# A change to a kernel

A Trainium2 kernel in raw Bass. Each change is traced through the code before it is run; then its result is given, and at the end why.

## The inputs

From the reference program:

~~~python
kernel_name = 'mk_decoder_postln_d1_seqx_r2_c735e5'
~~~

The reference program's inputs, by name, type and shape:

~~~text
x: float32 [16, 224, 512]
ctx_1024: float32 [16, 750, 512]
L0_attn_Wq: float32 [32, 32]
L0_attn_Wk: float32 [32, 32]
L0_attn_Wv: float32 [32, 32]
L0_attn_Wu: float32 [512, 512]
L0_attn_bu: float32 [512]
L0_xattn_Wq: float32 [512, 512]
L0_xattn_bq: float32 [512]
L0_xattn_Wk: float32 [512, 512]
L0_xattn_bk: float32 [512]
L0_xattn_Wv: float32 [512, 512]
L0_xattn_bv: float32 [512]
L0_ffn_wf: float32 [512, 512]
L0_ffn_uf: float32 [512, 512]
L0_ffn_bf: float32 [512]
L0_ffn_wi: float32 [512, 512]
L0_ffn_ui: float32 [512, 512]
L0_ffn_bi: float32 [512]
L0_ffn_wc: float32 [512, 512]
L0_ffn_uc: float32 [512, 512]
L0_ffn_bc: float32 [512]
L0_ffn_wo: float32 [512, 512]
L0_ffn_uo: float32 [512, 512]
L0_ffn_bo: float32 [512]
L0_ffn_in_c: float32 [512]
~~~

## The kernel

This version passes the check below. Parts that the changes do not touch are left out, as marked.

~~~python
from contextlib import ExitStack
import numpy as np
import concourse.bass as bass
from concourse import mybir
F32 = mybir.dt.float32
F32R = mybir.dt.float32r
BF16 = mybir.dt.bfloat16
ALU = mybir.AluOpType
ACT = mybir.ActivationFunctionType
AX = mybir.AxisListType
B, T, D = 16, 224, 512
H, C = 16, 32
TC = 2
R = T // TC
KC = D // 128
TX = 750
XC, XR = 6, 125
XH = TX // 2
G = 4
NG = H // G
NEG = -1.0e30
EPS = 1e-5
def wait(eng, sem, value):
    if not (isinstance(value, int) and value <= 0):
        eng.wait_ge(sem, value)
def within(n, end):
    return not isinstance(n, int) or 0 <= n < end
def self_attention(nc, io, x1):
    with ExitStack() as ctx:
        def sb(name, shape, dt=F32):
            return ctx.enter_context(nc.sbuf_tensor("a_" + name, shape, dt))
        def sem(name):
            return ctx.enter_context(nc.semaphore("a_" + name))
        identity = sb("identity", [128, 128])
        identity_b = sb("identity_b", [R, R], BF16)
        mask = sb("mask", [R, G, R], BF16)
        wq3 = sb("wq3", [C, 3, C])
        wk3 = sb("wk3", [C, 3, C])
        a_f = sb("a_f", [3 * C, 3 * C])
        a_stack = sb("a_stack", [3 * C, 3 * C], F32R)
        wv_diag = sb("wv_diag", [128, 128])
# ... lines 42 to 48 stand in the diff
        v_hi = sb("v_hi", [R, 2, TC, 128], F32R)
        v_lo = sb("v_lo", [R, 2, TC, 128], F32R)
        zs = sb("zs", [3 * C, 2, G, T], F32R)
        nmax = sb("nmax", [R, 2, TC, G])
        rsum = sb("rsum", [R, 2, TC, G])
        rinv = sb("rinv", [R, 2, TC, G])
        p0 = sb("p0", [R, 2, G, R])
        p1 = sb("p1", [R, 2, G, T])
        pt0_hi = sb("pt0_hi", [R, 2, G, T], F32R)
# ... lines 58 to 67 stand in the diff
        veps = sb("veps", [R, TC, 1])
        mhalf = sb("mhalf", [R, TC, 1])
        rstd = sb("rstd", [R, TC, 1])
        xn = sb("xn", [R, TC, D])
        ps_s = ctx.enter_context(nc.psum_tensor("a_ps_s", [128, 3, 512], F32))
        ps_t = ctx.enter_context(nc.psum_tensor("a_ps_t", [128, 3, 512], F32))
        ps_y = ctx.enter_context(nc.psum_tensor("a_ps_y", [128, 2, 512], F32))
        const_ready = sem("const_ready")
        w_in = sem("w_in")
        diag_in = sem("diag_in")
        bu_in = sem("bu_in")
        prep_id = sem("prep_id")
        prep_mm = sem("prep_mm")
        prep_act = sem("prep_act")
        prep_dve = sem("prep_dve")
        xs_in = [sem(f"xs_in{i}") for i in range(NG)]
        v_in = [sem(f"v_in{i}") for i in range(NG)]
        res_in = sem("res_in")
# ... lines 86 to 91 left out
        zl_done = sem("zl_done")
# ... lines 93 to 97 left out
        t_done = sem("t_done")
        pth_done = sem("pth_done")
        ptl_done = sem("ptl_done")
        pv_done = sem("pv_done")
# ... lines 102 to 108 stand in the diff
        veps_done = sem("veps_done")
        rstd_done = sem("rstd_done")
        xn_done = sem("xn_done")
        stored = sem("stored")
        STEPS = B * NG
        block = ctx.enter_context(nc.Block())
        @block.sync
        def _(sp):
# ... lines 117 to 120 left out
            sp.wait_ge(const_ready, 1)
            for g in range(G):
                sp.dma_start(wv_diag[C * g:C * g + C, C * g:C * g + C], io["wv"]).then_inc(diag_in, 16)
            sp.dma_start(bu_all[:], io["bu"].rearrange("(a d) -> a d", a=1).to_broadcast((R, D))).then_inc(bu_in, 16)
            def loads(b, g):
                n = NG * b + g
                wait(sp, xl_done, n - 3)
                for j in range(3):
                    sp.dma_start(xs_raw[C * j:C * j + C, g, :, :],
                                 io["xt"][b, :, G * g:G * g + G, :]).then_inc(xs_in[g], 16)
                if g >= 2:
# ... lines 132 to 147 stand in the diff
                sp.dma_start(x1[b].rearrange("(c p) d -> p c d", p=R), xn[:]).then_inc(stored, 16)
            for b in range(3):
                for g in range(NG):
                    loads(b, g)
            with sp.Fori(3, B) as b:
                for g in range(NG):
# ... lines 154 to 159 stand in the diff
            sp.wait_ge(stored, 16 * B)
        @block.tensor
        def _(pe):
            pe.wait_ge(const_ready, 5)
            pe.wait_ge(w_in, 7 * 16)
            pe.wait_ge(diag_in, 4 * 16)
            pe.matmul(ps_y[0:3 * C, 0, 0:3 * C], wq3[:, :, :], wk3[:, :, :], start=True, stop=True).then_inc(prep_mm, 1)
            for k in range(KC):
                if k >= 2:
                    pe.wait_ge(prep_dve, k)
                pe.matmul(ps_s[:, k % 2, :], wv_diag[:], wu_raw[:, k, :], start=True, stop=True).then_inc(prep_mm, 1)
            def z(n, g):
                if not within(n, STEPS):
                    return
                wait(pe, xl_done, n + 1)
                for half in range(2):
                    wait(pe, zl_done, 2 * (n - 1) + half + 1)
                    wait(pe, yl_done, 2 * (n - 5) + half + 1)
                    pe.matmul(ps_y[0:3 * C, half, 0:2 * T], a_stack[:], xs[:, g, 2 * half:2 * half + 2, :],
                              start=True, stop=True).then_inc(z_done, 1)
            def s(n, g):
                if not within(n, STEPS):
                    return
                wait(pe, zl_done, 2 * (n + 1))
# ... lines 184 to 197 left out
            def t(n, g):
                if not within(n, STEPS):
                    return
                wait(pe, norm_done, 2 * (n + 1))
                for half in range(2):
                    wait(pe, ptl_done, 3 * (n - 1) + half + 1)
                    for h in (2 * half, 2 * half + 1):
                        at = (h % 2) * T
                        pe.transpose(ps_t[0:R, half, at:at + R], p0[:, g % 2, h, :], identity[0:R, 0:R])
                        mm = pe.transpose(ps_t[0:R, half, at + R:at + T], p1[:, g % 2, h, 0:R], identity[0:R, 0:R])
                    mm.then_inc(t_done, 1)
                wait(pe, ptl_done, 3 * n)
                for h in range(G):
                    mm = pe.transpose(ps_t[0:R, 2, h * R:h * R + R], p1[:, g % 2, h, R:T], identity[0:R, 0:R])
                mm.then_inc(t_done, 1)
            def pv(n, g, b):
                if not within(n, STEPS):
                    return
                wait(pe, ptl_done, 3 * (n + 1))
                wait(pe, vl_done, n + 1)
                last_z = min(n + 4, STEPS - 1) if isinstance(n, int) else n + 4
# ... lines 219 to 226 stand in the diff
                                  start=(i == 0), stop=False, skip_group_check=True)
                        later = ps_y[:, half, 0:2 * T].rearrange("p (h t) -> p h t", h=2)[:, :, R:T]
# ... lines 229 to 266 stand in the diff
            act.activation(a_f[:], ps_y[0:3 * C, 0, 0:3 * C], ACT.Copy, scale=float(D) ** -0.5).then_inc(prep_act, 1)
            act.wait_ge(prep_act, 1)
            act.activation(a_stack[:], a_f[:], ACT.Copy).then_inc(prep_act, 1)
# ... lines 270 to 275 stand in the diff
                wait(act, t_done, 3 * (n - 1))
                for bank in banks:
                    wait(act, max_done, 3 * n + bank + 1)
                    c = 0 if bank == 0 else 1
                    for h in range(G) if bank == 0 else (2 * bank - 2, 2 * bank - 1):
                        src = ps_s[0:R, 0, h * R:h * R + R] if c == 0 else ps_s[0:R, bank, (h % 2) * T:(h % 2) * T + T]
                        e = act.activation((p1 if c else p0)[:, g % 2, h, :], src, ACT.Exp, bias=nmax[:, g % 2, c, h:h + 1],
                                           accum_out=rsum[:, g % 2, c, h:h + 1])
                    e.then_inc(exp_done, 1)
            def pth(n, g):
                if not within(n, STEPS):
                    return
                wait(act, pv_done, 2 * (n - 1))
                for half in range(2):
                    wait(act, t_done, 3 * n + half + 1)
# ... lines 291 to 305 stand in the diff
                    return
                wait(act, s_done, 3 * (n - 1))
                for half in range(2):
                    wait(act, z_done, 2 * n + half + 1)
# ... lines 310 to 332 stand in the diff
            dve.tensor_tensor(a_stack[2 * C:3 * C, :], a_f[2 * C:3 * C, :], a_stack[2 * C:3 * C, :], ALU.subtract).then_inc(prep_dve, 1)
# ... lines 334 to 339 stand in the diff
                wait(dve, xs_in[g], 48 * (b + 1))
                wait(dve, s_done, 3 * (n - 3))
                dve.tensor_copy(xs[:, g, :, :], xs_raw[:, g, :, :]).then_inc(xh_done, 1)
            def vh(n, g, b):
                if not within(n, STEPS):
# ... lines 345 to 348 left out
            def smax(n, g, banks):
                if not within(n, STEPS):
# ... lines 351 to 359 left out
            def inverse(n, g):
                if not within(n, STEPS):
# ... lines 362 to 365 left out
            def ptl(n, g, banks):
                if not within(n, STEPS):
                    return
                for bank in banks:
                    wait(dve, pth_done, 3 * n + bank + 1)
                    if bank < 2:
                        hi, lo = (pt[:, g % 2, 2 * bank:2 * bank + 2, :] for pt in (pt0_hi, pt0_lo))
                        src = ps_t[0:R, bank, 0:2 * T]
                    else:
# ... lines 375 to 387 stand in the diff
                    return
                for half in range(2):
# ... lines 390 to 402 stand in the diff
                for c in range(TC):
                    wait(dve, r_done, TC * b + c + 1)
                    dve.bn_stats(stats[:, c, :], r[:, c, :]).then_inc(stats_done, 1)
                for c in range(TC):
                    dve.wait_ge(prep_act, 1)
                    wait(dve, stats_done, TC * b + c + 1)
                    dve.bn_aggr(mv[:, c, :], stats[:, c, :]).then_inc(mv_done, 1)
                wait(dve, mv_done, TC * (b + 1))
                dve.tensor_scalar(veps[:, :, 0], mv[:, :, 1], EPS, None, ALU.add).then_inc(veps_done, 1)
            def norm(b):
# ... lines 413 to 416 left out
                for c in range(TC):
                    dve.tensor_scalar(xn[:, c, :], r[:, c, :], mv[:, c, 0:1], rstd[:, c, :], ALU.subtract, ALU.mult)\
                       .then_inc(xn_done, 1)
            xh(0, 0, 0)
            xh(1, 1, 0)
# ... lines 422 to 428 stand in the diff
                    smax(n, g, (0,))
                    ptl(n - 2, (g - 2) % NG, (0,))
                    smax(n, g, (1, 2))
# ... lines 432 to 452 stand in the diff
            pool.memset(wv_diag[:], 0.0).then_inc(const_ready, 1)
            pool.memset(identity[:], 1.0).then_inc(const_ready, 1)
            pool.memset(mask[:], 0.0).then_inc(const_ready, 1)
            pool.memset(mhalf[:], -0.5).then_inc(const_ready, 1)
            pool.wait_ge(const_ready, 4)
            pool.affine_select(out=identity[:], in_=identity[:], compare_op=ALU.is_equal, fill=0.0, base=0,
                               pattern=[[-1, 128]], channel_multiplier=1).then_inc(prep_id, 1)
            pool.affine_select(out=mask[:], in_=mask[:], compare_op=ALU.is_ge, fill=NEG, base=0,
# ... lines 461 to 467 stand in the diff
                wait(pool, xh_done, n + 1)
                wait(pool, norm_done, 2 * (n - 3))
                wait(pool, vl_done, n - 5)
                low = xs[C:2 * C, g, :, :]
                pool.tensor_tensor(low, xs_raw[C:2 * C, g, :, :], low, ALU.subtract).then_inc(xl_done, 1)
            def vl(n, g):
                if not within(n, STEPS):
                    return
                wait(pool, vh_done, n + 1)
                wait(pool, xl_done, min(n + 6, STEPS) if isinstance(n, int) else n + 6)
                wait(pool, pv_done, 2 * (n - 1))
                pool.tensor_tensor(v_lo[:, g % 2, :, :], v_raw[:, g, :, :], v_hi[:, g % 2, :, :], ALU.subtract)\
                    .then_inc(vl_done, 1)
            def normalise(n, g):
                if not within(n, STEPS):
                    return
                wait(pool, rinv_done, n + 1)
                wait(pool, xl_done, min(n + 4, STEPS) if isinstance(n, int) else n + 4)
# ... lines 486 to 499 stand in the diff
                wait(pool, veps_done, b + 1)
                wait(pool, xn_done, TC * b)
                pool.tensor_tensor(rstd[:], veps[:], mhalf[:], ALU.pow).then_inc(rstd_done, 1)
                wait(pool, rstd_done, b + 1)
            xl(0, 0)
            xl(1, 1)
            xl(2, 2)
            def steps(b):
# ... lines 508 to 519 stand in the diff
                steps(b)
            steps(B - 1)
            steps(B)
            power(B - 1)
def split_weights(nc, name, plan):
    with ExitStack() as ctx:
# ... lines 526 to 531 left out
        def _(sp):
            for i, (dram, _, _) in enumerate(plan):
# ... lines 534 to 536 left out
        def _(act):
            for i, (_, hi, _) in enumerate(plan):
                act.wait_ge(landed[i % 2], 16 * (i // 2 + 1))
                act.activation(hi[:], raw[i % 2][:], ACT.Copy).then_inc(rounded, 1)
        @block.vector
        def _(dve):
            for i, (_, hi, lo) in enumerate(plan):
                dve.wait_ge(rounded, i + 1)
                dve.tensor_tensor(lo[:], raw[i % 2][:], hi[:], ALU.subtract).then_inc(split, 1)
def cross_attention(nc, io, x1, x2):
    with ExitStack() as ctx:
        def sb(name, shape, dt=F32):
            return ctx.enter_context(nc.sbuf_tensor("x_" + name, shape, dt))
        def sem(name):
            return ctx.enter_context(nc.semaphore("x_" + name))
        identity = sb("identity", [128, 128])
# ... lines 553 to 562 left out
        weight_products(nc, io, identity, m_hi, m_lo, zbias, kbias, qk_bias, bv_all, mhalf)
# ... lines 564 to 594 left out
        ps_s = ctx.enter_context(nc.psum_tensor("x_ps_s", [128, 4, 512], F32))
        ps_g = ctx.enter_context(nc.psum_tensor("x_ps_g", [128, 2, 512], F32))
        ps_h = ctx.enter_context(nc.psum_tensor("x_ps_h", [128, 2, 512], F32))
# ... lines 598 to 627 left out
        r_done = sem("r_done")
# ... lines 629 to 632 left out
        xn_done = sem("xn_done")
# ... lines 634 to 638 left out
        def _(sp):
# ... lines 640 to 648 left out
            def store(b):
                sp.wait_ge(xn_done, TC * (b + 1))
# ... lines 651 to 653 left out
            with sp.Fori(2, B) as b:
# ... lines 655 to 660 left out
        def _(pe):
            pe.wait_ge(pad_done, 2)
            def x1_turn(b):
                wait(pe, x1_in, 16 * (b + 1))
                wait(pe, otl_done, b - 1)
                for k in range(KC):
                    for c in range(TC):
                        mm = pe.transpose(ps_g[:, k // 2, (k % 2) * T + c * R:(k % 2) * T + c * R + R],
                                          x1_raw[:, c, 128 * k:128 * k + 128], identity[0:R, 0:R])
                mm.then_inc(x1t_done, 1)
            def p_turn(b):
                wait(pe, exp_done, TC * (b + 1))
                for j in range(XC):
                    for c in range(TC):
                        mm = pe.transpose(ps_s[0:XR, j // 2, (j % 2) * T + c * R:(j % 2) * T + c * R + R],
                                          p[:, c, XR * j:XR * j + XR], identity[0:R, 0:R])
                mm.then_inc(pt_done, 1)
            def zt(b):
                wait(pe, x1tl_done, b + 1)
                wait(pe, r_done, TC * (b - 1))
                for ck in range(KC):
                    i = 0
                    for m, x in ((m_hi, x1t_hi), (m_lo, x1t_hi), (m_hi, x1t_lo)):
                        for k in range(KC):
                            mm = pe.matmul(pair(ps_h, ck), m[:, k, 128 * ck:128 * ck + 128], x[:, k, :],
                                           start=(i == 0), stop=(i == 3 * KC - 1))
                            i += 1
                mm.then_inc(zt_done, 1)
            def ot(b):
                wait(pe, ptl_done, b + 1)
                wait(pe, cxl_done, XC * (b + 1))
                wait(pe, x1tl_done, min(b + 2, B) if isinstance(b, int) else b + 2)
                for dk in range(KC):
                    i = 0
                    for v, q in ((cx_hi, pt_hi), (cx_lo, pt_hi), (cx_hi, pt_lo)):
                        for j in range(XC):
                            mm = pe.matmul(pair(ps_g, dk), v[:, j, 128 * dk:128 * dk + 128], q[:, j, :],
                                           start=(i == 0), stop=(i == 3 * XC - 1))
                            i += 1
                mm.then_inc(ot_done, 1)
            def s(b):
# ... lines 702 to 704 left out
                for c in range(TC):
                    i = 0
                    for z, x in ((zt_hi, ct_hi), (zt_hi, ct_lo), (zt_lo, ct_hi)):
                        for k in range(KC):
                            for half in range(2):
                                mm = pe.matmul(ps_s[0:R, 2 * c + half, 0:XH + 1], z[:, k, c * R:c * R + R],
                                               x[:, k, half * XH:half * XH + XH + 1], start=(i == 0), stop=(i == 3 * KC - 1))
                            i += 1
                    mm.then_inc(s_done, 1)
            def out(b):
                wait(pe, otl_done, b + 1)
                wait(pe, ztl_done, min(b + 2, B) if isinstance(b, int) else b + 2)
                for c in range(TC):
                    i = 0
                    for y, w in ((ot_hi, wv_hi), (ot_hi, wv_lo), (ot_lo, wv_hi)):
                        for k in range(KC):
                            mm = pe.matmul(ps_h[0:R, c, :], y[:, k, c * R:c * R + R], w[:, k, :],
                                           start=(i == 0), stop=(i == 3 * KC - 1))
                            i += 1
                mm.then_inc(out_done, 1)
# ... lines 725 to 738 left out
            with pe.Fori(1, B) as b:
# ... lines 740 to 742 left out
        def _(act):
            def x1th(b):
                wait(act, x1t_done, b + 1)
                wait(act, zt_done, b)
                act.activation(x1t_hi[:, 0:2, :], ps_g[:, 0, 0:2 * T], ACT.Copy)
                act.activation(x1t_hi[:, 2:4, :], ps_g[:, 1, 0:2 * T], ACT.Copy).then_inc(x1th_done, 1)
            def cth(b):
                wait(act, ct_in, 16 * (b + 1))
                wait(act, s_done, TC * b)
                for k in range(KC):
                    act.activation(ct_hi[:, k, 0:TX], ct_raw[:, k, :], ACT.Copy).then_inc(cth_done, 1)
            def pth(b):
                wait(act, pt_done, b + 1)
                wait(act, ot_done, b)
                for j in range(XC // 2):
                    a = act.activation(pt_hi[:, 2 * j:2 * j + 2, :], ps_s[0:XR, j, 0:2 * T], ACT.Copy)
# ... lines 759 to 765 left out
            def oth(b):
                wait(act, ot_done, b + 1)
                wait(act, out_done, b)
                act.activation(ot_hi[:, 0:2, :], ps_g[:, 0, 0:2 * T], ACT.Copy)
                act.activation(ot_hi[:, 2:4, :], ps_g[:, 1, 0:2 * T], ACT.Copy).then_inc(oth_done, 1)
            def cxh(b):
                wait(act, cx_in, 16 * (b + 1))
                wait(act, ot_done, b)
                for j in range(XC):
                    act.activation(cx_hi[:, j, :], cx_raw[:, j, :], ACT.Copy).then_inc(cxh_done, 1)
            def exp(b):
                wait(act, pt_done, b)
                wait(act, rinv_done, b)
                for c in range(TC):
                    wait(act, shift_done, TC * b + c + 1)
                    act.activation(p[:, c, :].rearrange("p (a t) -> p a t", a=2), ps_s[0:R, 2 * c:2 * c + 2, 0:XH],
                                   ACT.Exp, bias=shift[:, c:c + 1], accum_out=rsum[:, c:c + 1]).then_inc(exp_done, 1)
            def step(b):
# ... lines 784 to 792 left out
                if within(b, B):
                    cxh(b)
                    exp(b)
            step(0)
            with act.Fori(1, B) as b:
# ... lines 798 to 800 left out
        def _(dve):
            def x1tl(b):
                wait(dve, x1th_done, b + 1)
                dve.tensor_tensor(x1t_lo[:, 0:2, :], ps_g[:, 0, 0:2 * T], x1t_hi[:, 0:2, :], ALU.subtract)
                dve.tensor_tensor(x1t_lo[:, 2:4, :], ps_g[:, 1, 0:2 * T], x1t_hi[:, 2:4, :], ALU.subtract).then_inc(x1tl_done, 1)
            def row_bias(b):
                for c in range(TC):
                    wait(dve, dot_done, TC * b + c)
                    dve.tensor_tensor_reduce(out=dot[:], in0=x1_raw[:, c, :], in1=kbias[:], scale=1.0, scalar=0.0,
                                             op0=ALU.mult, op1=ALU.add, accum_out=rowdot[:, c:c + 1]).then_inc(dot_done, 1)
                wait(dve, dot_done, TC * (b + 1))
                wait(dve, shift_done, TC * b)
                dve.tensor_scalar(rowbias[:], rowdot[:], qk_bias[:, 0:1], None, ALU.add).then_inc(rowbias_done, 1)
            def ptl(b):
                wait(dve, pth_done, b + 1)
                for j in range(XC // 2):
                    q = dve.tensor_tensor(pt_lo[:, 2 * j:2 * j + 2, :], ps_s[0:XR, j, 0:2 * T], pt_hi[:, 2 * j:2 * j + 2, :],
                                          ALU.subtract)
                q.then_inc(ptl_done, 1)
            def ztl(b):
                wait(dve, zth_done, b + 1)
                for k in range(KC):
                    q = dve.scalar_tensor_tensor(out=zt_lo[:, k, :], in0=pair(ps_h, k), scalar=zbias[:, k:k + 1],
                                                 in1=zt_hi[:, k, :], op0=ALU.add, op1=ALU.subtract)
                q.then_inc(ztl_done, 1)
            def otl(b):
                wait(dve, oth_done, b + 1)
                dve.tensor_tensor(ot_lo[:, 0:2, :], ps_g[:, 0, 0:2 * T], ot_hi[:, 0:2, :], ALU.subtract)
                dve.tensor_tensor(ot_lo[:, 2:4, :], ps_g[:, 1, 0:2 * T], ot_hi[:, 2:4, :], ALU.subtract).then_inc(otl_done, 1)
            def row_max(b):
                wait(dve, rowbias_done, b + 1)
                for c in range(TC):
# ... lines 833 to 835 left out
                    dve.tensor_tensor(biased_max[:, c:c + 1], smax[:, c:c + 1], rowbias[:, c:c + 1], ALU.add).then_inc(biased_done, 1)
                    wait(dve, biased_done, TC * b + c + 1)
                    wait(dve, exp_done, TC * (b - 1) + c + 1)
                    dve.tensor_tensor(shift[:, c:c + 1], rowbias[:, c:c + 1], biased_max[:, c:c + 1], ALU.subtract)\
                       .then_inc(shift_done, 1)
            def residual(b):
                wait(dve, out_done, b + 1)
                wait(dve, x1b_done, b + 1)
                for c in range(TC):
                    dve.scalar_tensor_tensor(out=r[:, c, :], in0=ps_h[0:R, c, :], scalar=rinv[:, c:c + 1], in1=x1b[:, c, :],
                                             op0=ALU.mult, op1=ALU.add).then_inc(r_done, 1)
                for c in range(TC):
                    wait(dve, r_done, TC * b + c + 1)
                    dve.bn_stats(stats[:, c, :], r[:, c, :]).then_inc(stats_done, 1)
                for c in range(TC):
                    dve.wait_ge(pad_done, 1)
                    wait(dve, stats_done, TC * b + c + 1)
                    dve.bn_aggr(mv[:, c, :], stats[:, c, :]).then_inc(mv_done, 1)
                wait(dve, mv_done, TC * (b + 1))
                dve.tensor_scalar(veps[:, :, 0], mv[:, :, 1], EPS, None, ALU.add).then_inc(veps_done, 1)
            def inverse(b):
                wait(dve, exp_done, TC * (b + 1))
                wait(dve, r_done, TC * b)
                dve.reciprocal(rinv[:], rsum[:]).then_inc(rinv_done, 1)
            def norm(b):
                wait(dve, rstd_done, b + 1)
                wait(dve, stored, 16 * b)
                for c in range(TC):
                    dve.tensor_scalar(xn[:, c, :], r[:, c, :], mv[:, c, 0:1], rstd[:, c, :], ALU.subtract, ALU.mult)\
                       .then_inc(xn_done, 1)
            def step(b):
# ... lines 867 to 877 left out
                if within(b - 1, B):
                    residual(b - 1)
# ... lines 880 to 883 left out
            with dve.Fori(1, B) as b:
# ... lines 885 to 887 left out
        def _(pool):
            pool.memset(ct_hi[:, :, TX:TX + 2].bitcast(F32), 0.0).then_inc(pad_done, 1)
            pool.memset(ct_lo[:, :, TX:TX + 2].bitcast(F32), 0.0).then_inc(pad_done, 1)
            def step(b):
                if within(b, B):
                    for k in range(KC):
                        wait(pool, cth_done, KC * b + k + 1)
                        pool.tensor_tensor(ct_lo[:, k, 0:TX], ct_raw[:, k, :], ct_hi[:, k, 0:TX], ALU.subtract).then_inc(ctl_done, 1)
                    for j in range(XC):
                        wait(pool, cxh_done, XC * b + j + 1)
                        pool.tensor_tensor(cx_lo[:, j, :], cx_raw[:, j, :], cx_hi[:, j, :], ALU.subtract).then_inc(cxl_done, 1)
                if within(b - 1, B):
                    wait(pool, veps_done, b)
                    wait(pool, xn_done, TC * (b - 1))
                    pool.tensor_tensor(rstd[:], veps[:], mhalf[:], ALU.pow).then_inc(rstd_done, 1)
                if within(b, B):
                    wait(pool, x1_in, 16 * (b + 1))
                    wait(pool, r_done, TC * b)
                    pool.tensor_tensor(x1b[:], x1_raw[:], bv_all[:, :].rearrange("p (a d) -> p a d", a=1).to_broadcast((R, TC, D)),
                                       ALU.add).then_inc(x1b_done, 1)
            step(0)
            with pool.Fori(1, B) as b:
                step(b)
            step(B)
def weight_products(nc, io, identity, m_hi, m_lo, zbias, kbias, qk_bias, bv_all, mhalf):
    with ExitStack() as ctx:
        wq = ctx.enter_context(nc.sbuf_tensor("xp_wq", [128, KC, D], F32))
        wk = ctx.enter_context(nc.sbuf_tensor("xp_wk", [128, KC, D], F32))
        bq = ctx.enter_context(nc.sbuf_tensor("xp_bq", [128, KC, 1], F32))
        bk = ctx.enter_context(nc.sbuf_tensor("xp_bk", [128, KC, 1], F32))
        bk_all = ctx.enter_context(nc.sbuf_tensor("xp_bk_all", [128, KC, R], F32))
        ones = ctx.enter_context(nc.sbuf_tensor("xp_ones", [128, R], F32))
        ps = ctx.enter_context(nc.psum_tensor("xp_ps", [128, 8, 512], F32))
# ... lines 921 to 928 left out
        def _(sp):
            sp.dma_start(wq[:], io["xwq"].rearrange("(k p) e -> p k e", p=128)).then_inc(w_in, 16)
            sp.dma_start(wk[:], io["xwk"].rearrange("(k p) e -> p k e", p=128)).then_inc(w_in, 16)
            sp.dma_start(bv_all[:], io["xbv"].rearrange("(a d) -> a d", a=1).to_broadcast((R, D))).then_inc(w_in, 16)
# ... lines 933 to 937 left out
        def _(pool):
            pool.memset(identity[:], 1.0).then_inc(made, 1)
# ... lines 940 to 942 left out
            pool.affine_select(out=identity[:], in_=identity[:], compare_op=ALU.is_equal, fill=0.0, base=0,
                               pattern=[[-1, 128]], channel_multiplier=1).then_inc(made, 1)
        @block.vector
        def _(dve):
# ... lines 947 to 950 left out
            for dk in range(KC):
                dve.wait_ge(hi_done, dk + 1)
                dve.tensor_tensor(m_lo[:, dk, :], ps[:, dk, :], m_hi[:, dk, :], ALU.subtract).then_inc(lo_done, 1)
# ... lines 954 to 958 left out
        def _(act):
            for dk in range(KC):
                act.wait_ge(mm_done, dk + 1)
                act.activation(m_hi[:, dk, :], ps[:, dk, :], ACT.Copy).then_inc(hi_done, 1)
        @block.tensor
        def _(pe):
            pe.wait_ge(w_in, 80)
            for dk in range(KC):
                for k in range(KC):
                    mm = pe.matmul(ps[:, dk, :], wq[:, k, 128 * dk:128 * dk + 128], wk[:, k, :], start=(k == 0), stop=(k == KC - 1))
                mm.then_inc(mm_done, 1)
# ... lines 970 to 975 left out
            for k in range(KC):
                mm = pe.matmul(ps[0:R, 6, 0:1], bk_all[:, k, :], bq[:, k, :], start=(k == 0), stop=(k == KC - 1))
            mm.then_inc(mm_done, 1)
def feed_forward(nc, io, x2, out):
    with ExitStack() as ctx:
        c_hi = ctx.enter_context(nc.sbuf_tensor("f_c_hi", [128, KC, T], F32R))
        c_lo = ctx.enter_context(nc.sbuf_tensor("f_c_lo", [128, KC, T], F32R))
        identity = ctx.enter_context(nc.sbuf_tensor("f_identity", [128, 128], F32))
        wo, uo = (tuple(ctx.enter_context(nc.sbuf_tensor(f"f_{n}_{part}", [128, KC, D], F32R)) for part in ("hi", "lo"))
                  for n in ("wo", "uo"))
        recurrence(nc, io, x2, identity, c_hi, c_lo, wo, uo)
        output_gate(nc, io, x2, out, identity, c_hi, c_lo, wo, uo)
def recurrence(nc, io, x2, identity, c_hi, c_lo, wo, uo):
    GATES = ("f", "i", "c")
    HC = KC // 2
    with ExitStack() as ctx:
        def sb(name, shape, dt=F32):
            return ctx.enter_context(nc.sbuf_tensor("f_" + name, shape, dt))
        def sem(name):
            return ctx.enter_context(nc.semaphore("f_" + name))
# ... lines 996 to 1010 left out
        ps_x = ctx.enter_context(nc.psum_tensor("f_ps_x", [128, 2, 512], F32))
# ... lines 1012 to 1035 left out
        def _(sp):
# ... lines 1037 to 1042 left out
            with nc.allow_non_contiguous_dma(reason="biases by partition"):
                for j, n in enumerate(GATES):
# ... lines 1045 to 1049 left out
            with sp.Fori(1, B) as b:
                load(b)
        @block.gpsimd
        def _(pool):
            pool.memset(identity[:], 1.0).then_inc(made, 1)
# ... lines 1055 to 1058 left out
            for i in range(6, 8):
# ... lines 1060 to 1064 left out
                pool.tensor_tensor(lo[:], w_raw[i % 3][:], hi[:], ALU.subtract).then_inc(w_split, 1)
        @block.tensor
        def _(pe):
            pe.wait_ge(made, 3)
            def x_turn(b):
                wait(pe, x2_in, 16 * (b + 1))
                wait(pe, xtl_done, b)
                for k in range(KC):
                    for q in range(TC):
                        mm = pe.transpose(ps_x[:, k // 2, (k % 2) * T + q * R:(k % 2) * T + q * R + R],
                                          x2_raw[:, q, 128 * k:128 * k + 128], identity[0:R, 0:R])
                mm.then_inc(xt_done, 1)
            def x_part(b):
                wait(pe, xtl_done, b + 1)
                for half in range(2):
                    for j, n in enumerate(GATES):
# ... lines 1081 to 1084 left out
                        for k2 in range(HC):
                            i = 0
                            for wp, xp in ((0, xt_hi), (1, xt_hi), (0, xt_lo)):
                                for k in range(KC):
                                    m = HC * half + k2
                                    mm = pe.matmul(region(bank, k2), w["w" + n][wp][:, k, 128 * m:128 * m + 128], xp[:, k, :],
                                                   start=(k2 == 0 and i == 0), stop=False, skip_group_check=True)
                                    i += 1
                mm.then_inc(xpart_done, 1)
            def c_part(b):
                wait(pe, cl_done, 2 * (b + 1))
                for half in range(2):
                    for j, n in enumerate(GATES):
# ... lines 1098 to 1100 left out
                        for k2 in range(HC):
                            i = 0
                            for up, cp in ((0, c_hi), (1, c_hi), (0, c_lo)):
                                for k in range(KC):
                                    m = HC * half + k2
                                    mm = pe.matmul(region(bank, k2), w["u" + n][up][:, k, 128 * m:128 * m + 128], cp[:, k, :],
                                                   start=False, stop=(i == 3 * KC - 1), skip_group_check=True)
                                    i += 1
                        mm.then_inc(gate_done, 1)
# ... lines 1110 to 1120 left out
        def _(act):
            act.wait_ge(b_in, 64)
            act.activation(bias[:, 0:2, :], bias_raw[:, 0:2, :], ACT.Copy, scale=0.5).then_inc(bias_done, 1)
            act.activation(bias[:, 2, :], bias_raw[:, 2, :], ACT.Copy).then_inc(bias_done, 1)
            act.wait_ge(bias_done, 2)
            def xth(b):
# ... lines 1127 to 1129 left out
                act.activation(xt_hi[:, 2:4, :], ps_x[:, 1, 0:2 * T], ACT.Copy).then_inc(xth_done, 1)
# ... lines 1131 to 1204 left out
def output_gate(nc, io, x2, out, identity, c_hi, c_lo, wo, uo):
    SLOTS = 4
    with ExitStack() as ctx:
        def sb(name, shape, dt=F32):
            return ctx.enter_context(nc.sbuf_tensor("o_" + name, shape, dt))
        def sem(name):
            return ctx.enter_context(nc.semaphore("o_" + name))
# ... lines 1212 to 1225 left out
        ps_x = ctx.enter_context(nc.psum_tensor("o_ps_x", [128, 2, 2, 512], F32))
        ps_o = ctx.enter_context(nc.psum_tensor("o_ps_o", [128, 2, 2, 512], F32))
# ... lines 1228 to 1238 left out
        r_done = sem("r_done")
# ... lines 1240 to 1266 left out
        def _(pe):
            for q in range(TC):
                i = 0
                for cp, up in ((c_hi, 0), (c_hi, 1), (c_lo, 0)):
                    for k in range(KC):
                        mm = pe.matmul(ps_o[0:R, 0, q, :], cp[:, k, q * R:q * R + R], uo[up][:, k, :],
# ... lines 1273 to 1275 left out
            def turn(i, u):
# ... lines 1277 to 1281 left out
                for k in range(KC):
                    for q in range(TC):
                        mm = pe.transpose(ps_x[:, s, k // 2, (k % 2) * T + q * R:(k % 2) * T + q * R + R],
                                          x2_raw[:, u % SLOTS, q, 128 * k:128 * k + 128], identity[0:R, 0:R])
                mm.then_inc(xt_done, 1)
            def product(i, u):
# ... lines 1288 to 1292 left out
                for q in range(TC):
                    j = 0
                    for xp, wp in ((xt_hi, 0), (xt_hi, 1), (xt_lo, 0)):
                        for k in range(KC):
                            mm = pe.matmul(ps_o[0:R, s, q, :], xp[:, s, k, q * R:q * R + R], wo[wp][:, k, :],
# ... lines 1298 to 1301 left out
            def steps(i):
                for u in range(SLOTS):
                    turn(i, u + 1)
                    product(i, u)
# ... lines 1306 to 1310 left out
        def _(act):
# ... lines 1312 to 1326 left out
            def steps(i):
                for u in range(SLOTS):
                    xth(SLOTS * i + u + 1, u + 1)
                    tanh(SLOTS * i + u, u)
# ... lines 1331 to 1335 left out
        def _(dve):
# ... lines 1337 to 1356 left out
            def statistics(n, u):
                if not within(n, B):
                    return
                s = u % 2
                wait(dve, r_done, n + 1)
                for q in range(TC):
                    v = dve.bn_stats(stats[:, s, q, :], r[:, s, q, :])
                v.then_inc(stats_done, 1)
                dve.wait_ge(base_done, 1)
                wait(dve, stats_done, n + 1)
                for q in range(TC):
                    v = dve.bn_aggr(mv[:, s, q, :], stats[:, s, q, :])
                v.then_inc(mv_done, 1)
                wait(dve, mv_done, n + 1)
                dve.tensor_scalar(veps[:, s, :, 0], mv[:, s, :, 1], EPS, None, ALU.add).then_inc(veps_done, 1)
# ... lines 1372 to 1381 left out
            def steps(i):
                for u in range(SLOTS):
                    n = SLOTS * i + u
                    xtl(n + 1, u + 1)
                    statistics(n - 1, u + 1)
                    with_base(n, u)
                    norm(n - 1, u + 1)
# ... lines 1389 to 1395 left out
        def _(pool):
            pool.memset(mhalf[:], -0.5).then_inc(made, 1)
            pool.wait_ge(made, 1)
            def residual(n, u):
                wait(pool, h_done, n + 1)
                wait(pool, y_done, n - 1)
                pool.tensor_tensor(r[:, u % 2, :, :], h[:, u % 2, :, :], x2_raw[:, u, :, :], ALU.add).then_inc(r_done, 1)
# ... lines 1403 to 1406 left out
            def steps(i):
                for u in range(SLOTS):
                    residual(SLOTS * i + u, u)
                    power(SLOTS * i + u, u)
# ... lines 1411 to 1454 left out
~~~

## The check

Each version is built for the chip and then run in the instruction-level simulator with its race detector on. The run must end, and the outputs must be finite and agree with the reference within bounds. A version can fail by a data race, a semaphore race, a deadlock, NaN or inf, wrong values, a read of memory that it has not written, or a refusal by the build. The simulator fills memory that was never written with NaN and refuses most reads of bytes that still belong to an earlier tile.

## Change 1, to the kernel above

~~~diff
--- before.py
+++ after.py
@@ -42,7 +42,10 @@
         wu_raw = sb("wu_raw", [128, KC, D])
         w_hi = sb("w_hi", [128, KC, D], F32R)
         w_lo = sb("w_lo", [128, KC, D], F32R)
+        identity_r = sb("identity_r", [R, R], F32R)
         bu_all = sb("bu_all", [R, D])
+        bu_hi = sb("bu_hi", [R, D], F32R)
+        bu_lo = sb("bu_lo", [R, D], F32R)
         xs_raw = sb("xs_raw", [3 * C, NG, G, T])
         xs = sb("xs", [3 * C, NG, G, T], F32R)
         v_raw = sb("v_raw", [R, NG, TC, 128])
@@ -58,10 +61,9 @@
         pt0_lo = sb("pt0_lo", [R, 2, G, T], F32R)
         pt1_hi = sb("pt1_hi", [R, 2, G, R], F32R)
         pt1_lo = sb("pt1_lo", [R, 2, G, R], F32R)
-        yt_hi = sb("yt_hi", [128, NG, T], F32R)
-        yt_lo = sb("yt_lo", [128, NG, T], F32R)
+        yt_hi = sb("yt_hi", [128, 2, NG, T], F32R)
+        yt_lo = sb("yt_lo", [128, 2, NG, T], F32R)
         xres = sb("xres", [R, TC, D])
-        xb = sb("xb", [R, TC, D])
         r = sb("r", [R, TC, D])
         stats = sb("stats", [R, TC, 6])
         mv = sb("mv", [R, TC, 2])
@@ -102,7 +104,6 @@
         yh_done = sem("yh_done")
         yl_done = sem("yl_done")
         wu_done = sem("wu_done")
-        xb_done = sem("xb_done")
         r_done = sem("r_done")
         stats_done = sem("stats_done")
         mv_done = sem("mv_done")
@@ -132,16 +133,16 @@
                     values(b, g - 2)
                 elif within(b - 1, B):
                     values(b - 1, g + 2)
-                if g == 2 and within(b - 3, B):
+                if g == 1 and within(b - 2, B):
+                    residual_input(b - 2)
+                if g == 3 and within(b - 3, B):
                     store(b - 3)
-                if g == 3 and within(b - 1, B):
-                    residual_input(b - 1)
             def values(b, g):
                 wait(sp, vl_done, NG * b + g - 3)
                 sp.dma_start(v_raw[:, g, :, :], io["x"][b, :, 128 * g:128 * g + 128]
                              .rearrange("(c p) d -> p c d", p=R)).then_inc(v_in[g], 16)
             def residual_input(b):
-                wait(sp, xb_done, b)
+                wait(sp, r_done, TC * b)
                 sp.dma_start(xres[:], io["x"][b].rearrange("(c p) d -> p c d", p=R)).then_inc(res_in, 16)
             def store(b):
                 sp.wait_ge(xn_done, TC * (b + 1))
@@ -154,6 +155,7 @@
                     loads(b, g)
             values(B - 1, 2)
             values(B - 1, 3)
+            residual_input(B - 2)
             residual_input(B - 1)
             for b in range(B - 3, B):
                 store(b)
@@ -219,8 +221,8 @@
                 for half in range(2):
                     wait(pe, zl_done, 2 * last_z + half + 1)
                     wait(pe, yl_done, 2 * (n - 1) + half + 1)
-                    if g == 0:
-                        wait(pe, r_done, TC * (b - 1) + half + 1)
+                    if g < TC and half == 1:
+                        wait(pe, r_done, TC * (b - 1) + g + 1)
                     terms = ((v_hi, pt0_hi, pt1_hi), (v_hi, pt0_lo, pt1_lo), (v_lo, pt0_hi, pt1_hi))
                     for i, (v, pt0, pt1) in enumerate(terms):
                         pe.matmul(ps_y[:, half, 0:2 * T], v[:, g % 2, 0, :], pt0[:, g % 2, 2 * half:2 * half + 2, :],
@@ -229,38 +231,46 @@
                         mm = pe.matmul(later, v[:, g % 2, 1, :], pt1[:, g % 2, 2 * half:2 * half + 2, :],
                                        start=False, stop=(i == 2), skip_group_check=True)
                     mm.then_inc(pv_done, 1)
-            def wu(b):
+            def wu(b, odd, c):
                 if not within(b, B):
                     return
-                wait(pe, yl_done, 2 * NG * (b + 1))
-                last_z = min(NG * b + 8, STEPS - 1) if isinstance(b, int) else NG * b + 8
-                for c in range(TC):
-                    wait(pe, zl_done, 2 * last_z + c + 1)
-                    i = 0
-                    for y, w in ((yt_hi, w_hi), (yt_hi, w_lo), (yt_lo, w_hi)):
-                        for k in range(KC):
-                            mm = pe.matmul(ps_y[0:R, c, :], y[:, k, c * R:c * R + R], w[:, k, :],
-                                           start=(i == 0), stop=(i == 3 * KC - 1))
-                            i += 1
-                    mm.then_inc(wu_done, 1)
-            pe.wait_ge(prep_dve, 1 + KC)
+                last_pv, last_z = NG * b + 3 + c, NG * b + 8 + c
+                if isinstance(b, int):
+                    last_pv, last_z = min(last_pv, STEPS - 1), min(last_z, STEPS - 1)
+                wait(pe, yl_done, 2 * (last_pv + 1))
+                wait(pe, zl_done, 2 * (last_z + 1))
+                if c == 1:
+                    wait(pe, r_done, TC * b + 1)
+                for bu in (bu_hi, bu_lo):
+                    pe.matmul(ps_y[0:R, 1, :], identity_r[:], bu[:], start=(bu is bu_hi), stop=False)
+                terms = ((yt_hi, w_hi), (yt_hi, w_lo), (yt_lo, w_hi))
+                for i, (y, w) in enumerate(terms):
+                    for k in range(KC):
+                        mm = pe.matmul(ps_y[0:R, 1, :], y[:, odd, k, c * R:c * R + R], w[:, k, :],
+                                       start=False, stop=(i == 2 and k == KC - 1))
+                mm.then_inc(wu_done, 1)
+            pe.wait_ge(prep_dve, 2 + KC)
             z(0, 0)
             z(1, 1)
-            def steps(b):
+            def steps(b, odd):
                 for g in range(NG):
                     n = NG * b + g
                     s(n, g)
                     if g == 3:
-                        wu(b - 1)
+                        wu(b - 1, 1 - odd, 0)
+                    if g == 0:
+                        wu(b - 2, odd, 1)
                     pv(n - 3, (g - 3) % NG, b if g == 3 else b - 1)
                     t(n - 1, (g - 1) % NG)
                     z(n + 2, (g + 2) % NG)
-            steps(0)
-            steps(1)
-            with pe.Fori(2, B - 1) as b:
-                steps(b)
-            steps(B - 1)
-            steps(B)
+            for b in range(4):
+                steps(b, b % 2)
+            with pe.Fori(2, B // 2 - 1) as i:
+                for odd in range(2):
+                    steps(2 * i + odd, odd)
+            for b in range(B - 2, B + 1):
+                steps(b, b % 2)
+            wu(B - 1, (B - 1) % 2, 1)
         @block.scalar
         def _(act):
             act.wait_ge(prep_mm, 1)
@@ -270,6 +280,10 @@
             for k in range(KC):
                 act.wait_ge(prep_mm, 2 + k)
                 act.activation(w_hi[:, k, :], ps_s[:, k % 2, :], ACT.Copy).then_inc(prep_act, 1)
+            act.wait_ge(const_ready, 5)
+            act.activation(identity_r[:], identity[0:R, 0:R], ACT.Copy).then_inc(prep_act, 1)
+            act.wait_ge(bu_in, 16)
+            act.activation(bu_hi[:], bu_all[:], ACT.Copy).then_inc(prep_act, 1)
             def exp(n, g, banks):
                 if not within(n, STEPS):
                     return
@@ -291,15 +305,15 @@
                     act.activation(pt0_hi[:, g % 2, 2 * half:2 * half + 2, :], ps_t[0:R, half, 0:2 * T], ACT.Copy).then_inc(pth_done, 1)
                 wait(act, t_done, 3 * (n + 1))
                 act.activation(pt1_hi[:, g % 2, :, :], ps_t[0:R, 2, 0:G * R], ACT.Copy).then_inc(pth_done, 1)
-            def yh(n, g, b):
+            def yh(n, g, b, odd):
                 if not within(n, STEPS):
                     return
                 if g == 0:
-                    wait(act, wu_done, TC * b)
+                    wait(act, wu_done, TC * (b - 1))
                 for half in range(2):
                     wait(act, pv_done, 2 * n + half + 1)
                     for h in (2 * half, 2 * half + 1):
-                        y = act.activation(yt_hi[C * h:C * h + C, g, :], ps_y[C * h:C * h + C, half, (h % 2) * T:(h % 2) * T + T], ACT.Copy)
+                        y = act.activation(yt_hi[C * h:C * h + C, odd, g, :], ps_y[C * h:C * h + C, half, (h % 2) * T:(h % 2) * T + T], ACT.Copy)
                     y.then_inc(yh_done, 1)
             def zh(n, g):
                 if not within(n, STEPS):
@@ -310,23 +324,23 @@
                     act.activation(zs[:, g % 2, 2 * half:2 * half + 2, :], ps_y[0:3 * C, half, 0:2 * T], ACT.Copy).then_inc(zh_done, 1)
             zh(0, 0)
             zh(1, 1)
-            def steps(b):
+            def steps(b, odd):
                 for g in range(NG):
                     n = NG * b + g
+                    late = g in (0, 3)
                     pth(n - 2, (g - 2) % NG)
-                    exp(n, g, (0, 1))
-                    if g == 3:
-                        exp(n, g, (2,))
-                    yh(n - 3, (g - 3) % NG, b)
-                    if g != 3:
+                    exp(n, g, (0, 1, 2) if late else (0, 1))
+                    yh(n - 3, (g - 3) % NG, b, odd if g == 3 else 1 - odd)
+                    if not late:
                         exp(n, g, (2,))
                     zh(n + 2, (g + 2) % NG)
-            steps(0)
-            steps(1)
-            with act.Fori(2, B - 1) as b:
-                steps(b)
-            steps(B - 1)
-            steps(B)
+            for b in range(4):
+                steps(b, b % 2)
+            with act.Fori(2, B // 2 - 1) as i:
+                for odd in range(2):
+                    steps(2 * i + odd, odd)
+            for b in range(B - 2, B + 1):
+                steps(b, b % 2)
         @block.vector
         def _(dve):
             dve.wait_ge(prep_act, 2)
@@ -334,6 +348,8 @@
             for k in range(KC):
                 dve.wait_ge(prep_act, 3 + k)
                 dve.tensor_tensor(w_lo[:, k, :], ps_s[:, k % 2, :], w_hi[:, k, :], ALU.subtract).then_inc(prep_dve, 1)
+            dve.wait_ge(prep_act, 4 + KC)
+            dve.tensor_tensor(bu_lo[:], bu_all[:], bu_hi[:], ALU.subtract).then_inc(prep_dve, 1)
             def xh(n, g, b):
                 if not within(n, STEPS):
                     return
@@ -375,13 +391,13 @@
                         hi, lo = (pt[:, g % 2, :, :] for pt in (pt1_hi, pt1_lo))
                         src = ps_t[0:R, 2, 0:G * R]
                     dve.tensor_tensor(lo, src, hi, ALU.subtract).then_inc(ptl_done, 1)
-            def yl(n, g, half):
+            def yl(n, g, odd, half):
                 if not within(n, STEPS):
                     return
                 wait(dve, yh_done, 2 * n + half + 1)
                 for h in (2 * half, 2 * half + 1):
-                    y = dve.tensor_tensor(yt_lo[C * h:C * h + C, g, :], ps_y[C * h:C * h + C, half, (h % 2) * T:(h % 2) * T + T],
-                                          yt_hi[C * h:C * h + C, g, :], ALU.subtract)
+                    y = dve.tensor_tensor(yt_lo[C * h:C * h + C, odd, g, :], ps_y[C * h:C * h + C, half, (h % 2) * T:(h % 2) * T + T],
+                                          yt_hi[C * h:C * h + C, odd, g, :], ALU.subtract)
                 y.then_inc(yl_done, 1)
             def zl(n, g):
                 if not within(n, STEPS):
@@ -390,13 +406,13 @@
                     wait(dve, zh_done, 2 * n + half + 1)
                     low = zs[2 * C:3 * C, g % 2, 2 * half:2 * half + 2, :]
                     dve.tensor_tensor(low, ps_y[2 * C:3 * C, half, 0:2 * T], low, ALU.subtract).then_inc(zl_done, 1)
-            def residual(b):
+            def residual(b, c):
                 if not within(b, B):
                     return
-                wait(dve, xb_done, b + 1)
-                for c in range(TC):
-                    wait(dve, wu_done, TC * b + c + 1)
-                    dve.tensor_tensor(r[:, c, :], ps_y[0:R, c, :], xb[:, c, :], ALU.add).then_inc(r_done, 1)
+                wait(dve, res_in, 16 * (b + 1))
+                wait(dve, wu_done, TC * b + c + 1)
+                wait(dve, xn_done, TC * b)
+                dve.tensor_tensor(r[:, c, :], ps_y[0:R, 1, :], xres[:, c, :], ALU.add).then_inc(r_done, 1)
             def statistics(b):
                 if not within(b, B):
                     return
@@ -422,7 +438,7 @@
             xh(2, 2, 0)
             zl(0, 0)
             zl(1, 1)
-            def steps(b):
+            def steps(b, odd):
                 for g in range(NG):
                     n = NG * b + g
                     inverse(n - 1, (g - 1) % NG)
@@ -432,21 +448,26 @@
                     ptl(n - 2, (g - 2) % NG, (1, 2))
                     xh(n + 3, (g + 3) % NG, b + (g + 3) // NG)
                     if g == 3:
-                        residual(b - 1)
-                    yl(n - 3, (g - 3) % NG, 0)
-                    yl(n - 3, (g - 3) % NG, 1)
+                        residual(b - 1, 0)
+                    if g == 0:
+                        residual(b - 2, 1)
+                    for half in range(2):
+                        yl(n - 3, (g - 3) % NG, odd if g == 3 else 1 - odd, half)
                     vh(n - 1, (g - 1) % NG, b if g else b - 1)
                     zl(n + 2, (g + 2) % NG)
-                    if g == 3:
-                        statistics(b - 1)
                     if g == 0:
+                        statistics(b - 2)
+                    if g == 1:
                         norm(b - 2)
-            for b in range(3):
-                steps(b)
-            with dve.Fori(3, B - 1) as b:
-                steps(b)
-            steps(B - 1)
-            steps(B)
+            for b in range(4):
+                steps(b, b % 2)
+            with dve.Fori(2, B // 2 - 1) as i:
+                for odd in range(2):
+                    steps(2 * i + odd, odd)
+            for b in range(B - 2, B + 1):
+                steps(b, b % 2)
+            residual(B - 1, 1)
+            statistics(B - 1)
             norm(B - 1)
         @block.gpsimd
         def _(pool):
@@ -461,7 +482,6 @@
                                pattern=[[0, G], [-1, R]], channel_multiplier=1).then_inc(prep_id, 1)
             pool.wait_ge(prep_id, 2)
             pool.tensor_copy(identity_b[:], identity[0:R, 0:R]).then_inc(const_ready, 1)
-            pool.wait_ge(bu_in, 16)
             def xl(n, g):
                 if not within(n, STEPS):
                     return
@@ -486,14 +506,6 @@
                 for c, p, w in ((0, p0, R), (1, p1, T)):
                     inv = rinv[:, g % 2, c, :].rearrange("p (h a) -> p h a", a=1).to_broadcast((R, G, w))
                     pool.tensor_tensor(p[:, g % 2, :, :], p[:, g % 2, :, :], inv, ALU.mult).then_inc(norm_done, 1)
-            def residual_bias(b):
-                if not within(b, B):
-                    return
-                wait(pool, res_in, 16 * (b + 1))
-                wait(pool, r_done, TC * b)
-                pool.tensor_tensor(xb[:], xres[:], bu_all[:, :].rearrange("p (a d) -> p a d", a=1).to_broadcast((R, TC, D)), ALU.add)\
-                    .then_inc(xb_done, 1)
-                wait(pool, xb_done, b + 1)
             def power(b):
                 if not within(b, B):
                     return
@@ -508,12 +520,10 @@
                 for g in range(NG):
                     n = NG * b + g
                     normalise(n - 1, (g - 1) % NG)
-                    if g == 0:
+                    if g == 1:
                         power(b - 2)
                     xl(n + 3, (g + 3) % NG)
                     vl(n - 2, (g - 2) % NG)
-                    if g == 1:
-                        residual_bias(b - 1)
             for b in range(3):
                 steps(b)
             with pool.Fori(3, B - 1) as b:
~~~

### Trace

**1. The hunks in order.**
- New SBUF `identity_r`, `bu_hi`, `bu_lo`.
- `yt_hi`/`yt_lo` gain a batch-parity axis of 2; `xb` goes.
- Semaphore `xb_done` goes.
- SP: `residual_input(b-2)` at g==1, `store(b-3)` at g==3; `residual_input` now waits on `r_done`, with one more call in the tail.
- PE `pv`: the `r_done` wait moves to half 1, g 0 and 1.
- PE `wu(b, odd, c)`: one call per c, always `ps_y` bank 1, bias added by matmul; loops re-split by parity.
- ACT and DVE prep: `identity_r`, `bu_hi`, `bu_lo`; `yh` parity and `exp` order.
- DVE: `residual(b, c)` reads `xres`; `statistics` moves to g==0 and `norm` to g==1.
- Pool: `residual_bias` and the `bu_in` wait go; `power` moves to g==1.

**2. Space.** Growth per partition is 7168 (yt) + 4096 (bu parts) + 448 - 4096 (xb) = 7616 B. The listed tensors total near 140 KB, far below the 208 KiB that the Trainium skill's SBUF page calls usable. PSUM stays 3+3+2 = 8 banks.

**3. Prep counts.** ACT raises `prep_act`: `a_f` 1, `a_stack` 2, `w_hi` 3 to 6, `identity_r` 7, `bu_hi` 8. DVE's `dve.wait_ge(prep_act, 4 + KC)` is 8, so it follows `bu_hi`. `prep_dve`: 1 for the `a_stack` subtract, 5 after `w_lo`, 6 after `bu_lo`; PE's `pe.wait_ge(prep_dve, 2 + KC)` is 6. Is `identity` finished when ACT copies it? `const_ready` reaches 5 only at `pool.tensor_copy(identity_b...)`, behind `pool.wait_ge(prep_id, 2)`, so yes. `bu_all` is covered by `act.wait_ge(bu_in, 16)`. Pool waits on neither ACT nor DVE in this prologue, so no cycle forms.

**4. Bias matmul legality.** `identity_r[:]` is [112,112] and `bu[:]` is [112,512], both F32R; the output `ps_y[0:R, 1, :]` is 512 fp32, one bank. `start` is true only for `bu_hi`; the following 13 matmuls (1 + 12) add over the same region, and the last has `i == 2 and k == KC - 1`. The bits are cleared once and every later matmul addresses the same columns. Identity times hi plus lo gives the bias once, with no cross product lost.

**5. wu's place in PE order.** For batch 0, c=0 runs at b=1, g=3, n=7. PE has issued pv up to 3 and z up to 8; `last_pv` = 3, `last_z` = 8. c=1 runs at b=2, g=0, n=8: pv up to 4, z up to 9; `last_pv` = 4, `last_z` = 9. Both match. For batch 12 at symbolic b=13, `last_z` is 56, below 63, so no clamp is needed. For batch 15 the integer branch clamps to 63 and 63.

Does bank 1 still have readers when wu starts? `yl_done >= 2*(last_pv+1)` covers yl, and yl follows yh; `zl_done >= 2*(last_z+1)` covers zl, which follows zh. The yh, yl, zh and zl readers of bank 1 are done.

**6. Bank 1 after wu.** Next on PE is pv. Half 0 writes bank 0, untouched by wu. Half 1 waits `TC*(b-1)+g+1`. At b=1, g=3 the call is pv(4), g=0, b=1: r_done >= 1, which is residual(0,0). At b=2, g=0 it is pv(5), g=1, passed b=1: r_done >= 2, residual(0,1). Those are exactly the pending reads. z half 1 comes behind the same pv. At the end, wu(14,·,1) at n=64 is followed by pv(61), r_done >= 30, which is residual(14,1). wu(15,·,0) at n=67 has no pv behind it, but the last `wu(B - 1, ..., 1)` waits `TC*b+1` = 31. No PSUM collision remains.

**7. yt parity.** yh and yl at g==3 handle batch b with `odd`; at the other g they handle b-1 with `1 - odd`. wu(b-1) uses `1 - odd` and wu(b-2) uses `odd`. Could batch b overwrite b-2 early? yh for pv(4b) waits `wu_done >= TC*(b-1)`, both pieces of b-2; yl follows `yh_done`. At b=2 that is 2, reached at n=8, before yh(8) at n=11. PE, ACT and DVE loops cover b=0..3, then 4..13, then 14..16: every batch once, parity correct.

**8. DVE buffers.** residual(b,c) waits `xn_done >= TC*b`, so norm(b-1) has read r and mv. residual(b-1,0) sits at steps(b) g=3, norm(b-2) at g=1 of the same trip: already issued. `veps` is rewritten by statistics(b) after residual(b); norm(b-1) had waited for `rstd`, so power(b-1) has read it. `xres` is reloaded only after `r_done >= TC*b`, so a load never overlaps the previous batch's reads, and `res_in` has one DMA in flight. The r_done order is batch 0 c0, c1, batch 1 c0, agreeing with `wu_done`.

**9. Is there a cycle among PE, ACT and DVE?** At n=8 PE's pv half 1 awaits residual(0,1); DVE reaches it after smax(8), ptl(6) and xh(11). s(8) precedes wu on PE, t(6) ran at n=7, and ACT's pth(6) precedes exp. wu needs only residual(0,0), yl(4) and zl(9) from DVE step 7. With g=0 now `late`, ACT's exp bank 2 needs smax(8,(1,2)), which DVE issues before residual. The chain closes. Parts of s, smax and vh are left out, but the diff alters none of them.

**10. Pool and norm.** Pool power(b-2) at step 4b+1 needs statistics(b-2) from DVE step 4b; DVE norm(b-2) closes step 4b+1. normalise(4b), ahead of power, needs inverse(4b), at the start of DVE step 4b+1. No loop. The removed `residual_bias` waits guarded only `xb` and `xres`; power has its own `veps_done` and `xn_done` waits.

**11. SP.** loads(b,1) waits residual(b-3,1), DVE step 4b-4; the first later load is x(4b+2), needed by xh at DVE step 4b-1. loads(b,3) waits norm(b-3), DVE step 4b-3; the next load is needed at step 4b+1. Input for residual(b-2,0), DVE step 4b-1, is issued in loads(b,1).

Tail: values(15,3) needs vl(59), pool step 61, before DVE step 63 wants `residual_input(14)`. residual_input(15) waits r_done 30, DVE step 64; only norm(14) at step 65 needs store(13), issued next. This suspected deadlock closes. Final DVE calls residual(15,1), statistics(15) and norm(15) match pool's `power(B - 1)`.

**12. Weighing.** No fault was found. The riskiest new access is wu's double use of bank 1 against residual's read; `if g < TC and half == 1` with `r_done >= TC*(b-1)+g+1` closes it, and `if c == 1` closes the tail. The forecast is a pass, with the remaining doubt in the unprinted lines.

Verdict before the run: it passes the check (chance of passing: 88 in 100).

### Result

The version passed the check.

## Why change 1 passed

A near version failed with a data race:

~~~text
PsumBankConflict: PSUM bank conflict (core 0): Activation READ(a_ps_y) and the earlier PE WRITE(a_ps_y) both use PSUM bank 7, partitions 64-95, and nothing orders them: the earlier instruction is PE instruction #2739 and engine Activation is only synchronized with PE instructions through #2719.
Prior Instruction I-2453 :  PE Matmult out=[dt.float32@a_ps_y_set+512:[[1024, 112], [1, 512]]] in=[dt.float32r@a_w_lo_set+512:[[2048, 128], [1, 512]], dt.float32r@a_yt_hi_set+336:[[1792, 128], [1, 112]]] start_tensor_calc=False stop_tensor_calc=False tile_size=(128, 128) tile_position=(0, 0) 
[cut]
~~~

From that version to this one:

~~~diff
--- before.py
+++ after.py
@@ -235,9 +235,11 @@
                 if not within(b, B):
                     return
-                if c == 0:
-                    wait(pe, yl_done, 2 * NG * (b + 1))
-                last_z = NG * b + 8 + c
-                last_z = min(last_z, STEPS - 1) if isinstance(b, int) else last_z
+                last_pv, last_z = NG * b + 3 + c, NG * b + 8 + c
+                if isinstance(b, int):
+                    last_pv, last_z = min(last_pv, STEPS - 1), min(last_z, STEPS - 1)
+                wait(pe, yl_done, 2 * (last_pv + 1))
                 wait(pe, zl_done, 2 * (last_z + 1))
+                if c == 1:
+                    wait(pe, r_done, TC * b + 1)
                 for bu in (bu_hi, bu_lo):
                     pe.matmul(ps_y[0:R, 1, :], identity_r[:], bu[:], start=(bu is bu_hi), stop=False)
~~~

The easiest place to break is `wu(b, odd, 1)` where the `last_z` clamp bites. In mid-kernel the `zl_done` wait alone reaches far enough: DVE issues zl(4b+9) after yl(4b+4) in the same step, and that yl waited for `yh_done`. For batch 14, `last_z` is 65 clamped to 63. zl(63) stands in DVE step 61, but the last bank-1 user, yl(60), stands in step 63. The near version made only `c == 0` wait on `yl_done`, so nothing held this wu behind yh(60).

The message fits. `a_yt_hi_set+336` is parity 0, k=1, c=1. With `a_w_lo_set+512` it is wu's 8th matmul. From pv(60) half 1 there are 12 transposes of t(62), then those 8: 2719 + 20 = 2739. The reader is likely yh(60), h=2, on partitions 64-95.

Here `wait(pe, yl_done, 2 * (last_pv + 1))` is 122 for that call, so both halves of yl(60), and yh before them, are done. The added `r_done` wait matters for batch 15, where no pv separates the two pieces; that case was not run alone. The rule, no unordered access by two engines to one bank and quadrant, is in the message and the Trainium skill's PSUM page.

On a chip. No chip run of this version is shown, and a pass in the simulator leaves that open.

The trace in hindsight. The forecast was right. Step 6 rightly closed the tail with `r_done` at 31. Step 5 tried batches 0, 12 and 15 but not batch 14 with c=1, where `last_pv` is 60 and `last_z` drops from 65 to 63; its general argument still covers that call. Step 9 leaned on left-out parts of s, smax and vh, which this diff does not alter. The result settles that doubt and the tail deadlock of step 11 for the simulator.

To carry over. When a matmul group takes over a PSUM bank in a software pipeline, check its waits at the clamped last trips too: a wait on a later stage that implied the readers were done in mid-loop may, once clamped, no longer do so.
